# A change to a kernel

A Trainium2 kernel in raw Bass. Each change is traced through the code before it is run; then its result is given, and at the end why.

## The inputs

From the reference program:

~~~python
kernel_name = 'mk_perceiver_d1_seqx_r4_73dd31'
~~~

The reference program's inputs, by name, type and shape:

~~~text
x: float32 [1, 128, 512]
ctx_2048: float32 [1, 12544, 512]
mask_BxS2_ff1: float32 [1, 12544]
L0_xattn_Wq: float32 [512, 512]
L0_xattn_bq: float32 [512]
L0_xattn_Wk: float32 [512, 512]
L0_xattn_bk: float32 [512]
L0_xattn_Wv: float32 [512, 512]
L0_xattn_bv: float32 [512]
L0_xattn_Wqf: float32 [64, 32]
L0_xattn_Wkf: float32 [64, 32]
L0_xattn_Wo: float32 [512, 512]
L0_xattn_bo: float32 [512]
L0_attn_w_qkv: float32 [1536, 512]
L0_attn_w_swiglu: float32 [4096, 512]
L0_attn_w_out: float32 [512, 2048]
L0_ffn_w_router: float32 [2, 512]
L0_ffn_w_fc: float32 [2, 2048, 512]
L0_ffn_w_proj: float32 [2, 512, 2048]
~~~

## The kernel

This version passes the check below. Parts that the changes do not touch are left out, as marked.

~~~python
import concourse.bass as bass
from concourse import mybir
from contextlib import ExitStack
P = 128
D = 512
KC = D // P
NH = 16
HD = D // NH
FD = 64
NF = NH * FD
S_CTX = 12544
HALF = 256
CHUNK = 2 * HALF
TILES = CHUNK // P
# ... lines 15 to 20 stand in the diff
NPAIR = NF // P
PAIR = 2 * HD
JOBS = 4
DFF = 2048
LN_EPS = 1e-5
RMS_EPS = 1.1920929e-07
DEN_EPS = 1e-8
CUM_EPS = 1e-6
GK, GQ, GV = 0, 1, 2
# ... lines 30 to 50 left out
def perceiver_kernel(nc, x_in, ctx_in, mask_in, wq_in, bq_in, wk_in, bk_in, wv_in, bv_in, bdq_in, bdk_in,
# ... lines 52 to 55 left out
    with ctx:
# ... lines 57 to 80 left out
        wk_hi = sb("wk_hi", [P, KC, KC, P], f32r, phase)
        wk_lo = sb("wk_lo", [P, KC, KC, P], f32r, phase)
        ctx_raw = sb("ctx_raw", [P, KC, HALF], f32, phase)
        ctx_hi = sb("ctx_hi", [P, 2, KC, CHUNK], f32r, phase)
        ctx_lo = sb("ctx_lo", [P, 2, KC, CHUNK], f32r, phase)
        wv_hi = sb("wv_hi", [P, KC, D], f32r, phase)
        wv_lo = sb("wv_lo", [P, KC, D], f32r, phase)
        bd = sb("bd", [P, 2, P], f32r, phase)
        keys_2 = sb("keys_2", [P, 2, NPAIR, CHUNK], f32r, phase)
        fb = sb("fb", [P, 2, 2, P], f32, phase)
        kf = sb("kf", [P, 2, NPAIR, P], f32, phase)
# ... lines 92 to 144 left out
        def high(g):
# ... lines 146 to 156 left out
        z0_T = staged(3 * KC * D + D, D).rearrange("p (k t) -> p k t", k=KC)
        q_T = staged(3 * KC * D + 2 * D, D).rearrange("p (k t) -> p k t", k=KC)
        bdq = staged(3 * KC * D + 3 * D, GF)
        bdk = staged(3 * KC * D + 3 * D + GF, P)
        sum_src = [early[:, i * KC * D:(i + 1) * KC * D] for i in range(2)]
        side_ps = ctx.enter_context(nc.psum_tensor("side_ps", [P, NPAIR, 2 * P], f32))
        v_bank, *f_ps, k_bank = [side_ps[:, 2 * b:2 * b + 2, :].rearrange("p a c -> p (a c)") for b in range(4)]
        kv_ps = ctx.enter_context(nc.psum_tensor("kv_ps", [P, NPAIR, 2, P], f32))
        kv_bank = [kv_ps[:, 2 * b:2 * b + 2, :, :].rearrange("p a b c -> p (a b c)") for b in range(4)]
# ... lines 166 to 171 stand in the diff
        key_sum_ps = [f_ps[0][:, 0:D // 2], v_bank[:, 0:D // 2]]
        read_ps = kv_bank[0:2]
        sum_cols, turn_cols = slice(0, 2 * PAIR), slice(PAIR, PAIR + P)
        wide_ps, second_ps = kv_bank[0], kv_bank[2]
        half_ps = [kv_bank[3], kv_bank[1]]
        x_loaded = sem("x_loaded")
        ident_loaded = sem("ident_loaded")
        wk_loaded = [sem(f"wk_loaded{i}") for i in range(3)]
        ctxa_loaded = [sem("ctxa_loaded0"), sem("ctxa_loaded1")]
# ... lines 181 to 214 left out
        ctx_lo_ready = sem("ctx_lo_ready")
# ... lines 216 to 218 left out
        k_done = sem("k_done")
        k_hi_ready = sem("k_hi_ready")
        k_lo_ready = sem("k_lo_ready")
# ... lines 222 to 224 left out
        f_done = sem("f_done")
        fb_ready = sem("fb_ready")
        fsum_ready = sem("fsum_ready")
        kf_ready = sem("kf_ready")
        kf_hi_ready = sem("kf_hi_ready")
        kf_lo_ready = sem("kf_lo_ready")
        ksum_added = sem("ksum_added")
# ... lines 232 to 281 left out
        def wait_loaded(eng, g):
# ... lines 283 to 285 left out
            elif g < NG_EARLY:
# ... lines 287 to 289 left out
        def low_half(eng, g, h):
            eng.wait_ge(w_hi_ready, 2 * SPLIT.index(g) + h + 1)
            ks = slice(2 * h, 2 * h + 2)
            return eng.tensor_tensor(low(g)[:, ks, :], raw(g)[:, ks, :], high(g)[:, ks, :].bitcast(f32),
# ... lines 294 to 296 left out
        def _(sp):
# ... lines 298 to 310 left out
            def load_half(h):
                sp.wait_ge(ctx_lo_ready, 2 * h - 4)
# ... lines 313 to 320 left out
            with sp.Fori(4, 4 + NPIECE) as h:
# ... lines 322 to 327 left out
            with sp.Fori(4 + NPIECE, NH_CTX) as h:
                load_half(h)
            sp.wait_ge(k_done, KC * (LAST + 1))
# ... lines 331 to 340 left out
            sp.wait_ge(f_done, JOBS * NT)
# ... lines 342 to 362 left out
        def _(pool):
# ... lines 364 to 369 left out
                                   half[:, 0:1].to_broadcast([P, m]), ALU.pow).then_inc(rstd_ready, 1)
            def split_ctx_low(g, s, t, raw=ctx_raw):
                pool.wait_ge(ctx_hi_ready, g - TILES + 1)
                cols = slice(t * P, (t + 1) * P)
                pool.tensor_tensor(ctx_lo[:, s, :, cols], raw[:, :, t % 2 * P:(t % 2 + 1) * P],
                                   ctx_hi[:, s, :, cols].bitcast(f32), ALU.subtract).then_inc(ctx_lo_ready, 1)
            def add_features(n, t, first=False):
                pool.wait_ge(kf_ready, n + 1)
                pool.wait_ge(consts_set, 2) if first else pool.wait_ge(ksum_added, n)
# ... lines 379 to 384 stand in the diff
                    if t < splits:
                        split_ctx_low(n + 2 * TILES + t, s, t)
                    add_features(n + t, t)
            pool.wait_ge(consts_set, 2)
            rstd(1, 8, 1)
            pool.wait_ge(wv_hi_ready, 1)
            pool.tensor_tensor(wv_lo[:, KC // 2:KC, :], wv_raw[:, KC // 2:KC, :],
                               wv_hi[:, KC // 2:KC, :].bitcast(f32), ALU.subtract).then_inc(wv_lo_ready, 1)
            for t in range(TILES):
                split_ctx_low(TILES + t, 1, t, (ctx_raw, ctx_raw_b)[t // 2])
# ... lines 395 to 401 stand in the diff
            period(LAST - 2, 0, splits=LAST_TILES)
            period(LAST - 1, 1, splits=0)
            pool.wait_ge(k_done, KC * (LAST + 1))
            pool.memset(ones_bv[:, 0, :], 1.0).then_inc(kv_zero, 1)
            pool.memset(read_k[:, :, :, :], 0.0).then_inc(kv_zero, 1)
            add_features(NT - 2, 0)
            pool.wait_ge(row_sums_ready, 2 * KC)
            pool.wait_ge(v_done, NT)
            pool.tensor_copy(w_o[:, :, SUM], row_sums[:, 0, :]).then_inc(sums_placed, 1)
# ... lines 411 to 413 left out
            for i in range(2):
                pool.wait_ge(squares_ready, i + 1)
                pool.tensor_tensor(stat[:, 10 + i:11 + i], stat[:, 10 + i:11 + i], rms_eps[:, :], ALU.add)\
# ... lines 417 to 421 left out
            pool.tensor_scalar(stat[:, 17:18], stat[:, 8:9], 1.0, None, ALU.add).then_inc(z1_scale_ready, 1)
# ... lines 423 to 434 left out
            step(pool.tensor_tensor(logit[:, 0:2], logit[:, 0:2], logit[:, 2:4], ALU.add))
# ... lines 436 to 439 left out
            pool.tensor_tensor(logit[:, 5:6], logit[:, 2:3], logit[:, 3:4], ALU.add).then_inc(total_ready, 1)
            step(pool.tensor_scalar(logit[:, 6:7], logit[:, 2:3], logit[:, 3:4], None, ALU.is_ge))
            step(pool.tensor_scalar(logit[:, 7:8], logit[:, 6:7], -1.0, 1.0, ALU.mult, ALU.add))
# ... lines 443 to 447 left out
        def _(act):
# ... lines 449 to 451 left out
            act.activation(stat[:, 31:32], half[:, :], ACT.Copy)
            def split_ctx_high(h, s, t):
                act.wait_ge(ctx_loaded, 16 * (h - 2))
                split_tile_high(s, t)
            def split_tile_high(s, t, raw=ctx_raw):
                act.activation(ctx_hi[:, s, :, t * P:(t + 1) * P], raw[:, :, t % 2 * P:(t % 2 + 1) * P], ACT.Copy)\
                   .then_inc(ctx_hi_ready, 1)
            def keys_high(c, s, m, src, n):
                act.wait_ge(k_done, KC * c + m + 1)
                for h in range(2):
                    rows = slice(PAIR * h, PAIR * (h + 1))
                    act.activation(keys_2[rows, s, 2 * m + h, 0:n], src[rows, 0:n], ACT.Identity,
                                   bias=bias_cols[rows, KC + m:KC + m + 1]).then_inc(k_hi_ready, 1)
            def values_high(n, t, first, bank=v_bank):
                act.wait_ge(v_done, n + 1)
                if not first:
                    act.wait_ge(kv_done, n - 1)
                act.activation(v_2[:, t % 2, :, 0, :], bank[:, :].rearrange("p (j e) -> p j e", e=PAIR),
                               ACT.Copy).then_inc(v_hi_ready, 1)
            def features_share(n, i, first):
                job = JOBS * n + i
                act.wait_ge(f_done, job + 1)
                if not (first and i < 2):
                    act.wait_ge(fsum_ready, job - 1)
                act.activation(fb[:, i % 2, :, :], f_ps[i % 2][:, :].rearrange("p (j x f) -> p j x f", j=2, x=2)
                               [:, :, 1, :], ACT.Copy).then_inc(fb_ready, 1)
            def features_high(n, t):
                act.wait_ge(kf_ready, n + 1)
                act.activation(kf_2[:, t % 2, :, 0, :], kf[:, t % 2, :, :], ACT.Copy).then_inc(kf_hi_ready, 1)
            def features_high_half(t, b):
# ... lines 482 to 491 stand in the diff
                    split_ctx_high(*x)
                features_share(n, 2, False)
                features_share(n, 3, False)
                for k in keys:
                    keys_high(*k)
            def tile_before_last(n, t):
                features_high(n - 1, 1)
                for i in range(JOBS):
                    features_share(n, i, False)
                values_high(n, t, False)
            def tile_last(n, t):
                features_share(n, 0, False)
                features_high_half(0, 0)
                features_share(n, 1, False)
                features_high_half(0, 1)
                for i in (2, 3):
                    features_share(n, i, False)
                values_high(n, t, False, k_bank)
                for b in range(2):
                    features_high_half(1, b)
# ... lines 512 to 522 stand in the diff
                act.wait_ge(wk_loaded[i], 16)
                act.activation(wk_hi[:, wk_parts[i], :, :], wk_raw[:, wk_parts[i], :, :], ACT.Copy).then_inc(wk_hi_ready, 1)
            def split_ctx0_high(i):
                raw, ks, at = ctx0_parts[i]
                act.activation(ctx_hi[:, 0, ks, at:at + HALF], raw[:, ks, :], ACT.Copy).then_inc(ctx0_hi_ready, 1)
            split_wk_high(0)
            for i in range(2):
                act.wait_ge(ctxa_loaded[i], 16)
                split_ctx0_high(i)
# ... lines 532 to 537 left out
            act.activation(bd[:, 0, :], bdk, ACT.Copy).then_inc(bd_hi_ready, 1)
            act.wait_ge(bias_loaded, 32)
            for m in range(KC):
                keys_high(0, 0, m, k_first[m], CHUNK)
                if m == 0:
                    act.wait_ge(wv_loaded, 16)
                    act.activation(wv_hi[:, :, :], wv_raw, ACT.Copy).then_inc(wv_hi_ready, 1)
                if m == 1:
                    act.wait_ge(ctx_loaded, 16)
                    for t in (0, 1):
                        split_tile_high(1, t)
            act.wait_ge(ctx3_loaded, 16)
            for t in (2, 3):
# ... lines 551 to 558 stand in the diff
            period(LAST - 5, 1, pieces=1)
            period(LAST - 4, 0, pieces=2)
            period(LAST - 3, 1, pieces=3)
            period(LAST - 2, 0, splits=LAST_TILES)
            period(LAST - 1, 1, splits=0, keys=HALF)
            def weight_high(g, hs=range(2)):
                wait_loaded(act, g)
                if SPLIT.index(g) >= HIS:
                    act.wait_ge(group_used, SPLIT[SPLIT.index(g) - HIS] + 1)
                for h in hs:
                    weight_half(g, h)
            def weight_half(g, h):
                ks = slice(2 * h, 2 * h + 2)
                act.activation(high(g)[:, ks, :], raw(g)[:, ks, :], ACT.Copy).then_inc(w_hi_ready, 1)
            tile_before_last(NT - 2, 0)
            act.wait_ge(v_done, TILES * LAST)
# ... lines 575 to 578 left out
            for b in (2, 3):
                act.activation(kv_parts[:, 2 * b:2 * b + 2, :, :], kv_ps[:, 2 * b:2 * b + 2, :, :], ACT.Copy)\
                   .then_inc(kv_left[1], 1)
            act.wait_ge(kv_zero, 2)
            for b in range(2):
                act.wait_ge(kvT_done, b + 1)
                for h in (1, 0):
# ... lines 586 to 588 left out
                    act.activation(read_k[rows, js, 1, cols], side_ps[rows, js, cols], ACT.Copy).then_inc(ksum_ready, 1)
            act.wait_ge(v_done, NT)
            act.wait_ge(f_done, JOBS * NT)
            for b in range(2):
                act.wait_ge(actT_done, b + 1)
                act.activation(act_T[:, 2 * b:2 * b + 2, :], turn_ps[b][:, 0:2 * P].rearrange("p (k t) -> p k t", k=2),
                               ACT.Copy).then_inc(actT_ready, 1)
            weight_high(GU[0])
            def turned_high(n, b):
                act.wait_ge(actT_done, 2 * n - 1 + b)
                act.activation(act_hi[:, 2 * b:2 * b + 2, :], turn_ps[b][:, 0:2 * P].rearrange("p (k t) -> p k t", k=2),
                               ACT.Copy).then_inc(act_hi_ready, 1)
# ... lines 601 to 610 left out
            act.activation(wr_2[:, :, 0:2], w_router[:, :, :], ACT.Copy, scale=-1.0).then_inc(wr_hi_ready, 1)
# ... lines 612 to 632 left out
            def hidden_turned(n):
                act.wait_ge(hidT_done, n + 1)
                t = hid_hi[n % 2][:, :, :] if n in DOWNS else hid_T2[n % 2]
                act.activation(t, f_ps[n % 2][:, :].rearrange("p (k t) -> p k t", k=KC), ACT.Copy)\
# ... lines 637 to 656 left out
            for n in range(2 * nd):
                act.wait_ge(group_used, GF_[n] + 1)
                act.activation(gate[:, n % 2, :], k_ps[n % 2], ACT.Copy, scale=0.5).then_inc(fc_half_ready, 1)
# ... lines 660 to 663 left out
                if n == 0:
                    act.wait_ge(rstd_ready, 3)
                    act.wait_ge(logit_done, 1)
                    act.activation(logit[:, 0:4], v_ps[0][:, 0:4], ACT.Copy, scale=stat[:, 8:9]).then_inc(logit_scaled, 1)
# ... lines 668 to 679 left out
        def _(pe):
            def three(out_ps, st_hi, st_lo, mv_hi, mv_lo, start, stop, **kw):
                pe.matmul(out_ps, st_lo, mv_hi, start=start, stop=False, **kw)
                pe.matmul(out_ps, st_hi, mv_lo, start=False, stop=False, **kw)
                return pe.matmul(out_ps, st_hi, mv_hi, start=False, stop=stop, **kw)
            def keys_0(m, b, first=False):
                cols = slice(b * HALF, (b + 1) * HALF)
                for k in range(KC):
                    if first and k % 2 == 0:
                        pe.wait_ge(ctx0_lo_ready, 2 * b + k // 2 + 1)
                    last = three(k_first[m][:, cols], wk_hi[:, m, k, :], wk_lo[:, m, k, :], ctx_hi[:, 0, k, cols],
                                 ctx_lo[:, 0, k, cols], k == 0, k == KC - 1)
                if b == 1:
                    last.then_inc(k_done, 1)
            def keys(c, s, m, jobs, n=CHUNK, apart=False):
                pe.wait_ge(ctx_lo_ready, TILES * (c - 1) + n // P)
                pe.wait_ge(k_lo_ready, 2 * (KC * c + m))
                for k in range(KC):
                    last = three(k_bank[:, 0:n], wk_hi[:, m, k, :], wk_lo[:, m, k, :],
                                 ctx_hi[:, s, k, 0:n], ctx_lo[:, s, k, 0:n], k == 0, k == KC - 1)
                    if k == KC - 1:
                        last.then_inc(k_done, 1)
                    if apart:
                        if k % 2 == 0:
                            feature_job(*jobs[k // 2])
                    elif k == 0:
                        for job in jobs:
                            feature_job(*job)
            def value_step(n, s, t, k, bank=v_bank):
                last = three(bank[:, :], ctx_hi[:, s, k, t * P:(t + 1) * P], ctx_lo[:, s, k, t * P:(t + 1) * P],
# ... lines 710 to 712 left out
            def values(n, s, t, jobs):
                for job in jobs:
                    feature_job(*job)
                pe.wait_ge(v_lo_ready, n)
                for k in range(KC):
                    value_step(n, s, t, k)
            def values_last(n, s, t, jobs):
                pe.wait_ge(v_lo_ready, n - t)
                if t == 1:
                    pe.wait_ge(k_lo_ready, 2 * KC * (LAST + 1))
                for k in range(KC):
                    value_step(n, s, t, k, k_bank if t else v_bank)
                    feature_job(*jobs[k])
            def values_0(jobs):
                pe.wait_ge(wv_lo_ready, 2)
                pe.wait_ge(k_lo_ready, 4)
                value_step(0, 0, 0, 0)
                feature_job(*jobs[0])
                value_step(0, 0, 0, 1)
                value_step(0, 0, 0, 2)
                pe.wait_ge(q_ready, 1)
                for j in range(NPAIR):
                    last = pe.matmul(kv_bank[j // 4][:, (j % 4) * P:(j % 4 + 1) * P], bdq[:, (j % 2) * P:(j % 2 + 1) * P],
                                     q_T[:, j // 2, :], start=True, stop=True)
                    if j % 4 == 3:
# ... lines 738 to 743 stand in the diff
                if not (first and t == 0 and i < 2):
                    pe.wait_ge(fsum_ready, JOBS * n + i - 1)
                for j in (2 * i, 2 * i + 1):
                    last = pe.matmul(f_ps[i % 2][:, (j % 2) * 2 * P:(j % 2 + 1) * 2 * P],
                                     keys_2[:, s, j, t * P:(t + 1) * P], bd[:, :, :].rearrange("p x f -> p (x f)"),
                                     start=True, stop=True)
                last.then_inc(f_done, 1)
            def key_values(n, t, first=False):
                pe.wait_ge(v_lo_ready, n + 1)
                pe.wait_ge(kf_lo_ready, n + 1)
                for j in range(NPAIR):
                    last = key_value(j, t, first and j % 2 == 0, False)
                last.then_inc(kv_done, 1)
# ... lines 757 to 761 left out
            def feature_sums(part, js):
                for j in js:
                    last = pe.matmul(side_ps[:, j, sum_cols].rearrange("p (x e) -> p x e", e=PAIR),
                                     kf[:, 1, j, :] if part else ksum_acc[:, j * P:(j + 1) * P],
# ... lines 766 to 768 left out
            def period_0():
                for t in range(TILES):
                    jobs = [(0, 0, t, t, i, True) for i in range(JOBS)]
                    if t == 0:
                        values_0(jobs)
                    else:
                        values(t, 0, t, jobs[0:2])
                    keys(1, 1, t, jobs[2:4], apart=t == 0)
                    if t == 1:
                        pe.wait_ge(qf_ready, 2)
# ... lines 779 to 789 stand in the diff
                n = TILES * c
                for t in range(LAST_TILES):
                    values_last(n + t, s, t, [(c, s, n + t, t, i) for i in range(JOBS)])
                    if t == 0:
                        key_values(n - 1, 1)
                def key_values_half(t, b, stop):
                    pe.wait_ge(kf_lo_ready, NT - 1 + 2 * t + b)
                    for j in range(b * NPAIR // 2, (b + 1) * NPAIR // 2):
                        last = key_value(j, t, False, stop)
                    return last
                pe.wait_ge(ksum_added, NT - 1)
# ... lines 801 to 805 left out
                pe.wait_ge(fsum_ready, JOBS * NT - 1)
                feature_sums(0, (2, 3))
                key_values_half(0, 1, False).then_inc(kv_done, 1)
                pe.wait_ge(fsum_ready, JOBS * NT)
                feature_sums(0, (4, 5))
                pe.wait_ge(kf_ready, NT)
                feature_sums(1, range(4))
                pe.wait_ge(kf_ready, NT + 1)
# ... lines 814 to 819 left out
            def keep_warm(n, by=None, of=None):
                for _ in range(n):
                    pe.matmul(k_bank[:, :], ident[:, :] if by is None else by, x_sb[:, :] if of is None else of,
                              start=True, stop=True)
            def transposes(ps, src):
                for k in range(KC):
                    last = pe.transpose(ps[:, k * P:(k + 1) * P], src[:, k * P:(k + 1) * P], ident[:, :])
# ... lines 827 to 837 left out
            def hi_hi(g, ps, x, cols, ks=range(KC)):
                wait_high(g)
                for k in ks:
                    pe.matmul(ps, x[:, k, :], high(g)[:, k, cols], start=k == 0, stop=False)
            def hi_lo(g, ps, x, cols, ks=range(KC)):
                for k in ks:
                    if k % 2 == 0:
                        wait_low(g, k // 2)
                    pe.matmul(ps, x[:, k, :], low(g)[:, k, cols], start=False, stop=False)
            def lo_hi(g, ps, x, cols, stop, ks=range(KC)):
                for k in ks:
                    last = pe.matmul(ps, x[:, k, :], high(g)[:, k, cols], start=False, stop=stop and k == KC - 1)
                return last
            full = slice(0, D)
            def group(g, ps):
                hi_hi(g, ps, act_hi, full)
                hi_lo(g, ps, act_hi, full)
                lo_hi(g, ps, act_lo, full, True).then_inc(group_used, 1)
# ... lines 856 to 860 left out
            def group_turning(g, ps, n, src, logits=None):
                pe.wait_ge(act_hi_ready, 2 * (n - 2) + 1)
                hi_hi(g, ps, act_hi, full, (0, 1))
                hi_lo(g, ps, act_hi, full, (0,))
                turn_half(n, 1, src)
                hi_lo(g, ps, act_hi, full, (1,))
                pe.wait_ge(actT_ready, 2 * n - 1)
                lo_hi(g, ps, act_lo, full, False, (0, 1))
                pe.wait_ge(act_hi_ready, 2 * (n - 2) + 2)
                hi_hi(g, ps, act_hi, full, (2, 3))
                hi_lo(g, ps, act_hi, full, (2, 3))
# ... lines 872 to 874 left out
                lo_hi(g, ps, act_lo, full, True, (2, 3)).then_inc(group_used, 1)
            def two_halves(outs, x, w, done, ready, between, n, src):
                with_sum, rest = slice(SUM, SUM + 1 + D // 2), slice(SUM + 1 + D // 2, SUM + 1 + D)
                def product(ps, cols, k):
                    return pe.matmul(ps, x[:, k, :], w[:, k, cols], start=k == 0, stop=k == KC - 1)
# ... lines 880 to 898 left out
            for m in range(KC):
                keys_0(m, 1, m == 0)
                if m == 0:
                    pe.wait_ge(ident_loaded, 16)
                    pe.wait_ge(z0_ready, 2)
                    transposes(f_ps[0], z0).then_inc(z0T_done, 1)
            pe.wait_ge(z0T_ready, 1)
            pe.wait_ge(wq_loaded, 32)
            for m in range(KC):
                for k in range(KC):
                    last = pe.matmul(f_ps[1][:, m * P:(m + 1) * P], wq[:, k, m * P:(m + 1) * P],
                                     z0_T[:, k, :], start=k == 0, stop=k == KC - 1)
# ... lines 911 to 921 stand in the diff
                for j in js:
                    for x in range(xs):
                        last = pe.matmul(side_ps[:, j, turn_cols], kv_parts[:, j, x, :], ident[:, :],
                                         is_transpose=True, start=False, stop=x == xs - 1, skip_group_check=True)
                return last
            def read_out(b):
                pe.wait_ge(kv_k_ready, 2 * b + 2)
                pe.wait_ge(ksum_ready, 2 * b + 2)
                for j in range(4 * b, 4 * b + 4):
# ... lines 931 to 955 left out
            for k in range(KC):
                if k == 2:
                    key_sum(0)
                last = pe.matmul(k_ps[0], act_lo[:, k, :], high(GQ)[:, k, :], start=False, stop=k == KC - 1)
# ... lines 960 to 975 left out
            def hidden_turn(n):
# ... lines 977 to 981 left out
                transposes(f_ps[n % 2], hid[:, n % 2, :]).then_inc(hidT_done, 1)
# ... lines 983 to 986 left out
            def hidden_down_split(n, g, first, last_one):
# ... lines 988 to 990 left out
                for ps, cols in down_outs(g, last_one):
                    for x, w, low_w in ((hid_hi, high(g), False), (hid_hi, low(g), True), (hid_lo, high(g), False)):
                        if x is hid_lo:
                            pe.wait_ge(hidT_lo_ready, i + 1)
                        for k in range(KC):
                            if low_w and k % 2 == 0:
                                wait_low(g, k // 2)
                            last = pe.matmul(ps, x[n % 2][:, k, :], w[:, k, cols],
                                             start=(first or last_one) and x is hid_hi and not low_w and k == 0,
# ... lines 1000 to 1030 left out
            for n in range(2 * nd + 2):
                if n == 0:
                    group_turning(GF_[0], k_ps[0], 4, x1, logits)
                elif n < 2 * nd:
# ... lines 1035 to 1042 left out
        def _(dve):
# ... lines 1044 to 1048 left out
            def moments_of(src):
                link(dve.bn_stats(stat[:, 0:6], src))
                link(dve.bn_aggr(stat[:, 6:8], stat[:, 0:6]))
                dve.tensor_scalar(stat[:, 8:9], stat[:, 7:8], LN_EPS, None, ALU.add).then_inc(var_ready, 1)
# ... lines 1053 to 1057 left out
            def keys_low(c, s, m, src, n):
                for h in range(2):
                    dve.wait_ge(k_hi_ready, 2 * (KC * c + m) + h + 1)
                    rows, other = slice(PAIR * h, PAIR * (h + 1)), slice(PAIR * (1 - h), PAIR * (2 - h))
                    dve.scalar_tensor_tensor(
                        out=keys_2[other, s, 2 * m + h, 0:n], in0=src[rows, 0:n],
                        scalar=bias_cols[rows, KC + m:KC + m + 1],
                        in1=keys_2[rows, s, 2 * m + h, 0:n].bitcast(f32), op0=ALU.add, op1=ALU.subtract)\
                       .then_inc(k_lo_ready, 1)
            def values_low(n, t, bank=v_bank):
                dve.wait_ge(v_hi_ready, n + 1)
                dve.tensor_tensor(v_2[:, t % 2, :, 1, :], bank[:, :].rearrange("p (j e) -> p j e", e=PAIR),
                                  v_2[:, t % 2, :, 0, :].bitcast(f32), ALU.subtract).then_inc(v_lo_ready, 1)
            def features_sum(n, t, i, first):
                if i == 0 and not first:
                    dve.wait_ge(ksum_added, n - 1)
                    dve.wait_ge(kf_lo_ready, n - 1)
                dve.wait_ge(fb_ready, JOBS * n + i + 1)
                dve.tensor_tensor(kf[:, t % 2, 2 * i:2 * i + 2, :],
                                  f_ps[i % 2][:, :].rearrange("p (j x f) -> p j x f", j=2, x=2)[:, :, 0, :],
                                  fb[:, i % 2, :, :], ALU.add).then_inc(fsum_ready, 1)
            def masked_features(n, t):
                dve.wait_ge(fsum_ready, JOBS * n + JOBS)
                dve.tensor_scalar(kf[:, t % 2, :, :], kf[:, t % 2, :, :], 0.0, mask[:, bass.ds(n, 1)], ALU.max,
                                  ALU.mult)\
                   .then_inc(kf_ready, 1)
            def features_low(n, t):
                dve.wait_ge(kf_hi_ready, n + 1)
                dve.tensor_tensor(kf_2[:, t % 2, :, 1, :], kf[:, t % 2, :, :], kf_2[:, t % 2, :, 0, :].bitcast(f32),
                                  ALU.subtract)\
                   .then_inc(kf_lo_ready, 1)
            def features_low_half(t, b):
                js = slice(b * NPAIR // 2, (b + 1) * NPAIR // 2)
                dve.wait_ge(kf_hi_ready, NT - 1 + 2 * t + b)
                dve.tensor_tensor(kf_2[:, t, js, 1, :], kf[:, t, js, :], kf_2[:, t, js, 0, :].bitcast(f32),
                                  ALU.subtract).then_inc(kf_lo_ready, 1)
            def masked_features_last(b):
                js = slice(b * NPAIR // 2, (b + 1) * NPAIR // 2)
# ... lines 1096 to 1107 stand in the diff
                    features_sum(n, t, i, False)
                masked_features(n, t)
                for k in keys:
                    keys_low(*k)
            def low_pieces(a, b):
                for g, h in PIECES[a:b]:
                    low_half(dve, g, h).then_inc(w_lo_ready, 1)
            def tile_before_last(n, t):
                for i in range(2):
                    features_sum(n, t, i, False)
                features_low(n - 1, 1)
                for i in range(2, JOBS):
                    features_sum(n, t, i, False)
                masked_features(n, t)
                values_low(n, t)
            def tile_last(n, t):
# ... lines 1124 to 1130 left out
                masked_features_last(1)
                features_low_half(1, 0)
                values_low(n, t, k_bank)
                features_low_half(1, 1)
            def qkv_low(i):
                g, k = BEFORE[i // KC], i % KC
                dve.wait_ge(qkv_hi_ready, i + 1)
                dve.tensor_tensor(low(g)[:, k, :], raw(g)[:, k, :], high(g)[:, k, :].bitcast(f32), ALU.subtract)\
                   .then_inc(qkv_lo_ready, 1)
# ... lines 1140 to 1146 stand in the diff
                        row_sum(sums, t)
# ... lines 1148 to 1154 stand in the diff
                    dve.tensor_scalar(qf_T[:, 4 * b:4 * b + 4, :], kv_bank[b].rearrange("p (k t) -> p k t", k=4),
                                      0.0, None, ALU.max).then_inc(qf_ready, 1)
            def wk_low(i):
                dve.wait_ge(wk_hi_ready, i + 1)
                dve.tensor_tensor(wk_lo[:, wk_parts[i], :, :], wk_raw[:, wk_parts[i], :, :],
                                  wk_hi[:, wk_parts[i], :, :].bitcast(f32), ALU.subtract).then_inc(wk_lo_ready, 1)
            def ctx0_low(i):
                raw, ks, at = ctx0_parts[i]
                dve.wait_ge(ctx0_hi_ready, i + 1)
                dve.tensor_tensor(ctx_lo[:, 0, ks, at:at + HALF], raw[:, ks, :],
                                  ctx_hi[:, 0, ks, at:at + HALF].bitcast(f32), ALU.subtract).then_inc(ctx0_lo_ready, 1)
# ... lines 1166 to 1176 left out
            dve.tensor_tensor(bd[:, 1, :], bdk, bd[:, 0, :].bitcast(f32), ALU.subtract)\
               .then_inc(bd_lo_ready, 1)
            dve.wait_ge(bias_loaded, 32)
            keys_low(0, 0, 0, k_first[0], CHUNK)
            dve.wait_ge(z0T_done, 1)
            dve.tensor_copy(z0_T, f_ps[0][:, :].rearrange("p (k t) -> p k t", k=KC)).then_inc(z0T_ready, 1)
            dve.wait_ge(wv_hi_ready, 1)
            dve.tensor_tensor(wv_lo[:, 0:KC // 2, :], wv_raw[:, 0:KC // 2, :],
                              wv_hi[:, 0:KC // 2, :].bitcast(f32), ALU.subtract).then_inc(wv_lo_ready, 1)
            for m in (1, 2):
                keys_low(0, 0, m, k_first[m], CHUNK)
            dve.wait_ge(q_done, 1)
            for m in range(KC):
                last = dve.tensor_scalar(q_T[:, m, :], f_ps[1][:, m * P:(m + 1) * P], bias_cols[:, m:m + 1],
                                         None, ALU.add)
            last.then_inc(q_ready, 1)
            keys_low(0, 0, 3, k_first[3], CHUNK)
# ... lines 1194 to 1205 stand in the diff
            qkv_low(3 * KC - 1)
            period(LAST - 2, 0)
            period(LAST - 1, 1, keys=HALF)
            tile_before_last(NT - 2, 0)
            tile_last(NT - 1, 1)
            dve.wait_ge(kv_done, NT)
            dve.tensor_reduce(kv_parts[:, 0:4, 0, :], kv_ps[:, 0:4, :, :].rearrange("p j x f -> p j f x"), AX.X, ALU.add)\
               .then_inc(kv_left[0], 1)
            dve.wait_ge(tail_small_loaded, 16 * 4)
            link(dve.scalar_tensor_tensor(out=x1[:, :], in0=x_sb[:, :], scalar=1.0, in1=bo[:, :], op0=ALU.mult,
                                          op1=ALU.add, accum_out=stat[:, 14:15]))
            dve.wait_ge(kv_zero, 2)
            for b in range(2):
                dve.wait_ge(kvT_done, b + 1)
                parts = side_ps[:, 4 * b:4 * b + 4, turn_cols].rearrange("p j (x e) -> p j e x", x=2)
                for h in range(2):
# ... lines 1222 to 1224 left out
                    dve.tensor_reduce(read_k[rows, js, 0, cols], parts[rows, :, cols, :], AX.X, ALU.add)                       .then_inc(kv_k_ready, 1)
            for b, cols in enumerate(halves):
# ... lines 1227 to 1229 left out
                link(dve.tensor_scalar(rden[:, hs].rearrange("p (j h) -> p j h", h=2), read[:, 1, :, :, 0], DEN_EPS, None,
                                       ALU.add))
# ... lines 1232 to 1238 left out
            def centered(n, ps, waits, col):
                waits[0]()
                link(dve.tensor_scalar(stat[:, col:col + 1], ps[0][:, 0:1], stat[:, 14:15], -1.0 / D, ALU.add, ALU.mult))
                for b, cols in enumerate(halves):
                    if b == 1:
                        waits[1]()
                    dve.scalar_tensor_tensor(out=x1[:, cols], in0=ps[b][:, 1 - b:1 - b + D // 2],
                                             scalar=stat[:, col:col + 1], in1=x1[:, cols], op0=ALU.add, op1=ALU.add)\
# ... lines 1247 to 1259 left out
            dve.tensor_scalar(stat[:, 8:9], stat[:, 7:8], LN_EPS, None, ALU.add)
            link(dve.tensor_scalar(stat[:, 9:10], stat[:, 7:8], 1.0 + RMS_EPS, RMS_EPS * LN_EPS, ALU.mult, ALU.add))
# ... lines 1262 to 1294 left out
            def hidden_low(n):
                dve.wait_ge(hidT_ready, n + 1)
                dve.tensor_tensor(hid_lo[n % 2][:, :, :], f_ps[n % 2][:, :].rearrange("p (k t) -> p k t", k=KC),
# ... lines 1298 to 1310 left out
            def wide_added(g, ps=wide_ps, scale=1.0, **kw):
                dve.wait_ge(group_used, g + 1)
                link(dve.scalar_tensor_tensor(out=x1[:, :], in0=ps, scalar=scale, in1=x1[:, :], op0=ALU.mult,
                                              op1=ALU.add, **kw))
# ... lines 1315 to 1317 left out
            dve.tensor_scalar(stat[:, 8:9], stat[:, 7:8], LN_EPS, None, ALU.add).then_inc(var_ready, 1)
# ... lines 1319 to 1337 left out
            for b, cols in enumerate(halves):
# ... lines 1339 to 1342 left out
                dve.scalar_tensor_tensor(out=hid[:, 0, cols], in0=half_ps[b][:, 0:D // 2], scalar=weight[1],
                                         in1=x1[:, cols], op0=ALU.mult, op1=ALU.add).then_inc(out_ready, 1)
# ... lines 1345 to 1395 left out
~~~

## The check

Each version is built for the chip and then run in the instruction-level simulator with its race detector on. The run must end, and the outputs must be finite and agree with the reference within bounds. A version can fail by a data race, a semaphore race, a deadlock, NaN or inf, wrong values, a read of memory that it has not written, or a refusal by the build. The simulator fills memory that was never written with NaN and refuses most reads of bytes that still belong to an earlier tile.

## Change 1, to the kernel above

~~~diff
--- before.py
+++ after.py
@@ -15,6 +15,7 @@
 NH_CTX = S_CTX // HALF
 LAST = NH_CTX // 2
 LAST_TILES = NH_CTX % 2 * (HALF // P)
+BURST = LAST - 7
 NT = S_CTX // P
 GRP = P // HD
 GF = GRP * FD
@@ -166,6 +167,8 @@
         k_first = [k_bank, v_bank, kv_bank[2], kv_bank[3]]
         k_ps, v_ps = [k_bank[:, :], v_bank[:, :]], [kv_bank[1], kv_bank[2]]
         turn_ps = [kv_bank[3], f_ps[1]]
+        def burst_banks(t):
+            return [f_ps[0], k_bank, f_ps[1], f_ps[0]] if t % 2 else [f_ps[0], f_ps[1], k_bank, f_ps[0]]
         o_ps = [v_bank, kv_bank[1]]
         val_ps = [kv_bank[1][:, 0:D // 2], kv_bank[2][:, 0:D // 2]]
         sum_ps = [f_ps[1][:, 0:D // 2], kv_bank[0][:, 0:D // 2]]
@@ -379,6 +382,13 @@
                 pool.tensor_tensor(ksum_acc[:, :].rearrange("p (j f) -> p j f", f=P),
                                    ksum_acc[:, :].rearrange("p (j f) -> p j f", f=P), kf[:, t % 2, :, :], ALU.add)\
                     .then_inc(ksum_added, 1)
+            def period_burst(c, s):
+                n = TILES * c
+                for t in range(TILES):
+                    pool.wait_ge(kf_ready, n + t + 1)
+                    split_ctx_low(n + 2 * TILES + t, s, t)
+                    pool.wait_ge(kf_lo_ready, n + t + 1)
+                    add_features(n + t, t)
             def period(c, s, splits=TILES):
                 n = TILES * c
                 for t in range(TILES):
@@ -395,7 +405,10 @@
             for t in range(TILES):
                 split_ctx_low(2 * TILES + t, 0, t)
                 add_features(t, t, first=t == 0)
-            with pool.Fori(1, LAST - 3, 2) as c:
+            with pool.Fori(1, BURST, 2) as c:
+                period_burst(c, 1)
+                period_burst(c + 1, 0)
+            with pool.Fori(BURST, LAST - 3, 2) as c:
                 period(c, 1)
                 period(c + 1, 0)
             period(LAST - 3, 1)
@@ -482,10 +495,30 @@
                 act.wait_ge(kf_ready, NT - 1 if t == 0 else NT + b)
                 js = slice(b * NPAIR // 2, (b + 1) * NPAIR // 2)
                 act.activation(kf_2[:, t, js, 0, :], kf[:, t, js, :], ACT.Copy).then_inc(kf_hi_ready, 1)
-            def tile(n, t, first=False, keys=(), splits=()):
+            def burst_share(n, t, i):
+                act.wait_ge(f_done, JOBS * n + i + 1)
+                act.wait_ge(fsum_ready, JOBS * n + i - 1)
+                both = burst_banks(t)[i].rearrange("p (j x f) -> p j x f", j=2, x=2)
+                last = act.activation(fb[:, i % 2, :, :], both[:, :, 1, :], ACT.Copy)
+                if i == 1:
+                    act.wait_ge(ksum_added, n - 1)
+                    act.wait_ge(kf_lo_ready, n - 1)
+                    last = act.activation(kf[:, t % 2, 2:4, :], both[:, :, 0, :], ACT.Copy)
+                last.then_inc(fb_ready, 1)
+            def tile_burst(n, t, keys, splits=()):
+                burst_share(n, t, 0)
+                burst_share(n, t, 1)
+                values_high(n, t, False)
+                burst_share(n, t, 2)
+                burst_share(n, t, 3)
+                for x in splits:
+                    split_ctx_high(*x)
+                features_high(n, t)
+                keys_high(*keys)
+            def tile(n, t, first=False, keys=(), splits=(), former=True):
                 for i in range(2):
                     features_share(n, i, first and t == 0)
-                if not (first and t == 0):
+                if former and not (first and t == 0):
                     features_high(n - 1, t - 1)
                 values_high(n, t, first)
                 for x in splits:
@@ -512,11 +545,17 @@
             def qkv_high(i):
                 g, k = BEFORE[i // KC], i % KC
                 act.activation(high(g)[:, k, :], raw(g)[:, k, :], ACT.Copy).then_inc(qkv_hi_ready, 1)
-            def period(c, s, splits=TILES, keys=CHUNK, pieces=0):
+            def period_burst(c, s):
+                n = TILES * c
+                for t in range(TILES):
+                    tile_burst(n + t, t, (c + 1, 1 - s, t, burst_banks(t)[1], CHUNK),
+                               splits=((2 * c + 4 + t // 2, s, t),))
+            def period(c, s, splits=TILES, keys=CHUNK, pieces=0, behind_burst=False):
                 n = TILES * c
                 for t in range(TILES):
                     tile(n + t, t, keys=((c + 1, 1 - s, t, k_bank, keys),),
-                         splits=((2 * c + 4 + t // 2, s, t),) if t < splits else ())
+                         splits=((2 * c + 4 + t // 2, s, t),) if t < splits else (),
+                         former=t > 0 or not behind_burst)
                     if pieces:
                         qkv_high(TILES * (pieces - 1) + t)
             def split_wk_high(i):
@@ -551,8 +590,12 @@
                 split_tile_high(1, t, ctx_raw_b)
             for t in range(TILES):
                 tile(t, t, first=t < 2, keys=((1, 1, t, k_bank, CHUNK),), splits=((4 + t // 2, 0, t),))
-            with act.Fori(1, LAST - 5, 2) as c:
-                period(c, 1)
+            features_high(TILES - 1, TILES - 1)
+            with act.Fori(1, BURST, 2) as c:
+                period_burst(c, 1)
+                period_burst(c + 1, 0)
+            for c in range(BURST, LAST - 5, 2):
+                period(c, 1, behind_burst=c == BURST)
                 period(c + 1, 0)
             act.wait_ge(early_loaded, 16 * NPIECE)
             act.wait_ge(row_sums_ready, 2 * KC)
@@ -738,6 +781,28 @@
                         last.then_inc(qf_done, 1)
                 feature_job(*jobs[1])
                 value_step(0, 0, 0, 3)
+            def burst_job(c, s, n, t, i):
+                if t == 0:
+                    pe.wait_ge(k_lo_ready, 2 * (KC * c + i + 1))
+                if i == 0:
+                    pe.wait_ge(fsum_ready, JOBS * n)
+                if i == 2:
+                    pe.wait_ge(k_lo_ready, 2 * (KC * (c + 1) + t))
+                if i == 3:
+                    pe.wait_ge(fsum_ready, JOBS * n + 1)
+                ps = burst_banks(t)[i]
+                for j in (2 * i, 2 * i + 1):
+                    last = pe.matmul(ps[:, (j % 2) * 2 * P:(j % 2 + 1) * 2 * P],
+                                     keys_2[:, s, j, t * P:(t + 1) * P], bd[:, :, :].rearrange("p x f -> p (x f)"),
+                                     start=True, stop=True)
+                last.then_inc(f_done, 1)
+            def burst_keys(c, s, n, m):
+                pe.wait_ge(ctx_lo_ready, TILES * c)
+                pe.wait_ge(fb_ready, JOBS * n + 2)
+                for k in range(KC):
+                    last = three(burst_banks(m)[1], wk_hi[:, m, k, :], wk_lo[:, m, k, :],
+                                 ctx_hi[:, s, k, :], ctx_lo[:, s, k, :], k == 0, k == KC - 1)
+                last.then_inc(k_done, 1)
             def feature_job(c, s, n, t, i, first=False):
                 if t == 0:
                     pe.wait_ge(k_lo_ready, 2 * (KC * c + i + 1))
@@ -779,11 +844,29 @@
                         pe.wait_ge(k_lo_ready, 2 * KC)
                     if t > 0:
                         key_values(t - 1, t + 1, first=t == 1)
-            def period(c, s, n_keys=CHUNK):
+            def period_burst(c, s):
+                n = TILES * c
+                for t in range(TILES):
+                    for i in (0, 1):
+                        burst_job(c, s, n + t, t, i)
+                    key_values(n + t - 1, t + 1)
+                    for i in (2, 3):
+                        burst_job(c, s, n + t, t, i)
+                    burst_keys(c + 1, 1 - s, n + t, t)
+                    if t < TILES - 1:
+                        values(n + t + 1, s, t + 1, ())
+                    else:
+                        values(n + t + 1, 1 - s, 0, ())
+            def period(c, s, n_keys=CHUNK, behind_burst=False):
                 n = TILES * c
                 for t in range(TILES):
                     jobs = [(c, s, n + t, t, i) for i in range(JOBS)]
-                    values(n + t, s, t, jobs[0:2])
+                    if t == 0 and behind_burst:
+                        pe.wait_ge(fsum_ready, JOBS * n)
+                        for job in jobs[0:2]:
+                            feature_job(*job)
+                    else:
+                        values(n + t, s, t, jobs[0:2])
                     keys(c + 1, 1 - s, t, jobs[2:4], n_keys)
                     key_values(n + t - 1, t + 1)
             def period_last(c, s):
@@ -911,11 +994,14 @@
             last.then_inc(q_done, 1)
             pe.wait_ge(bd_lo_ready, 1)
             period_0()
-            with pe.Fori(1, LAST - 3, 2) as c:
-                period(c, 1)
-                period(c + 1, 0)
-            period(LAST - 3, 1)
-            period(LAST - 2, 0)
+            values(TILES, 1, 0, ())
+            with pe.Fori(1, BURST, 2) as c:
+                period_burst(c, 1)
+                period_burst(c + 1, 0)
+            period(BURST, 1, behind_burst=True)
+            with pe.Fori(BURST + 1, LAST - 1, 2) as c:
+                period(c, 0)
+                period(c + 1, 1)
             period(LAST - 1, 1, HALF)
             period_last(LAST, 0)
             def turned_pairs(js, xs):
@@ -1096,12 +1182,29 @@
                 dve.wait_ge(fsum_ready, JOBS * (NT - 1) + 2 * b + 2)
                 dve.tensor_scalar(kf[:, 1, js, :], kf[:, 1, js, :], 0.0, mask[:, NT - 1:NT], ALU.max, ALU.mult)\
                    .then_inc(kf_ready, 1)
-            def tile(n, t, first=False, keys=()):
+            def burst_sum(n, t, i):
+                if i == 0:
+                    dve.wait_ge(ksum_added, n - 1)
+                    dve.wait_ge(kf_lo_ready, n - 1)
+                dve.wait_ge(fb_ready, JOBS * n + i + 1)
+                sums = kf[:, t % 2, 2 * i:2 * i + 2, :]
+                high = burst_banks(t)[i].rearrange("p (j x f) -> p j x f", j=2, x=2)[:, :, 0, :]
+                dve.tensor_tensor(sums, sums if i == 1 else high, fb[:, i % 2, :, :], ALU.add).then_inc(fsum_ready, 1)
+            def tile_burst(n, t, keys):
+                burst_sum(n, t, 0)
+                burst_sum(n, t, 1)
+                values_low(n, t)
+                burst_sum(n, t, 2)
+                burst_sum(n, t, 3)
+                masked_features(n, t)
+                features_low(n, t)
+                keys_low(*keys)
+            def tile(n, t, first=False, keys=(), former=True):
                 features_sum(n, t, 0, first)
                 features_sum(n, t, 1, False)
                 if first and t == 0:
                     queries_out()
-                else:
+                elif former:
                     features_low(n - 1, t - 1)
                 values_low(n, t)
                 for i in range(2, JOBS):
@@ -1140,7 +1243,11 @@
             def row_sum(i, k):
                 dve.tensor_reduce(row_sums[:, i, k:k + 1], sum_src[i][:, k * D:(k + 1) * D], AX.X, ALU.add)\
                    .then_inc(row_sums_ready, 1)
-            def period(c, s, keys=CHUNK, pieces=0, sums=None):
+            def period_burst(c, s):
+                n = TILES * c
+                for t in range(TILES):
+                    tile_burst(n + t, t, (c + 1, 1 - s, t, burst_banks(t)[1], CHUNK))
+            def period(c, s, keys=CHUNK, pieces=0, sums=None, behind_burst=False):
                 n = TILES * c
                 for t in range(TILES):
                     if sums is not None:
@@ -1148,7 +1255,7 @@
                     i = TILES * (pieces - 1) + t
                     if pieces and i:
                         qkv_low(i - 1)
-                    tile(n + t, t, keys=((c + 1, 1 - s, t, k_bank, keys),))
+                    tile(n + t, t, keys=((c + 1, 1 - s, t, k_bank, keys),), former=t > 0 or not behind_burst)
             def queries_out():
                 for b in range(2):
                     dve.wait_ge(qf_done, b + 1)
@@ -1194,12 +1301,13 @@
             dve.wait_ge(mask_loaded, 16)
             for t in range(TILES):
                 tile(t, t, first=t < 2, keys=((1, 1, t, k_bank, CHUNK),))
-            with dve.Fori(1, LAST - 7, 2) as c:
-                period(c, 1)
-                period(c + 1, 0)
+            features_low(TILES - 1, TILES - 1)
+            with dve.Fori(1, BURST, 2) as c:
+                period_burst(c, 1)
+                period_burst(c + 1, 0)
             dve.wait_ge(sums_loaded, 16 * 2)
             for i in range(2):
-                period(LAST - 7 + i, 1 - i, sums=i)
+                period(LAST - 7 + i, 1 - i, sums=i, behind_burst=i == 0)
             period(LAST - 5, 1, pieces=1)
             period(LAST - 4, 0, pieces=2)
             period(LAST - 3, 1, pieces=3)
~~~

### Trace

1. Hunks in order.
   - `BURST = LAST - 7`.
   - `burst_banks(t)`: even t gives f0, f1, k, f0; odd t gives f0, k, f1, f0.
   - Pool: `period_burst`, which waits on `kf_ready` and `kf_lo_ready` around the ctx_lo split, and a loop divided at BURST.
   - Activation queue: `burst_share`, `tile_burst` (touching `fb`, `kf`, `kf_2`), flag `former`, one added `features_high(TILES - 1, ...)`, loop division.
   - Tensor queue: `burst_job`, `burst_keys`, `period_burst`, `behind_burst`, one added `values(TILES, 1, 0, ())`, new loop bounds.
   - Vector queue: `burst_sum`, `tile_burst`, `former`, one added `features_low`, the loop's calls now `period_burst`.

2. Constants. NH_CTX = 12544/256 = 49, LAST = 24, LAST_TILES = 1·2 = 2, NT = 98, BURST = 17, KC = TILES = JOBS = 4.

3. Bank reuse inside a burst tile, taken at n=4, t=0 (c=1).
   - Job 0 goes to f0 after `fsum_ready >= JOBS * n` = 16, so every sum of tile 3 has been taken.
   - Job 1 goes to f1, covered by the same wait.
   - Job 2 goes to k_bank after `k_lo_ready >= 2 * (KC * (c + 1) + t)` = 16, which is keys (1, m=3) drained.
   - Job 3 returns to f0 after `fsum_ready` 17, so job 0 has been summed.
   - `burst_keys` overwrites f1 after `fb_ready >= JOBS * n + 2` = 18, raised by the second activation of share 1, the one that copies the high half to `kf`.
   
   At t=1, job 1 takes k_bank (held by job 2 of t=0, covered by fsum 20). Job 2 takes f1, held by keys m=0, covered by `k_lo_ready` 2·(8+1) = 18. A middle trip, c=9, t=2, repeats the even pattern. No two writers meet a reader without a wait.

4. Does the Vector engine read `fb[:, 1]` and `kf[:, t % 2, 2:4]` too early for i=1? `last.then_inc(fb_ready, 1)` sits on the later of two activations on one queue, and the Trainium skill's PSUM page calls ScalarE's queue strict FIFO and has engine-attached updates fire on completion. The sum waits on that count. The activation into `kf` first waits `ksum_added >= n - 1` and `kf_lo_ready >= n - 1`, so tile n-2's readers on Pool and Vector have finished. The Activation queue's own earlier `kf` read, in tile n-2's `features_high`, is covered by the same `kf_lo_ready` wait, since Vector's `features_low` there had waited for its `kf_hi_ready`. This closes.

5. Do the burst tiles wait in a ring? Values for tile n are issued one tile earlier, after `v_lo_ready` n; `values_high(n)` needs `v_done` n+1 and `kv_done` n-1, both earlier. `key_values(n-1)` needs `v_lo_ready` n and `kf_lo_ready` n, supplied by the former tile's `features_low(n, t)` or, at n=4, by the added `features_low(3, 3)`. `burst_keys` needs ctx_lo of chunk c+1, split during the previous chunk. Pool's split for c+2 waits on `kf_ready` of the same tile, which comes from sums not dependent on that split. No ring appears.

6. ctx_hi overwrite: `split_ctx_high` for chunk c+2 writes slot s, columns of tile t, after `values_high(n)` on the same queue has waited for `v_done` n+1; the keys of chunk c finished a period earlier. The lookahead `values(n + t + 1, 1 - s, 0, ())` at t=3 reads the other slot, whose ctx_lo was waited for in `burst_keys`. This holds.

7. Handover at chunk 17. Values 68 were issued ahead by the burst, so `behind_burst` skips them on the Tensor queue and substitutes `fsum_ready >= 272`. `former=False` skips the feature split already done at tile 67, on Activation and Vector alike. The counts match.

8. Chunk coverage by queue after the burst.
   - Pool: `Fori(17, 21, 2)` gives 17..20, then 21, 22, 23.
   - Activation: `range(17, 19, 2)` gives 17, 18, then 19..23.
   - Vector: 17, 18 by `LAST - 7 + i`, then 19..23.
   - Tensor: `period(BURST, 1, ...)` gives 17; then `pe.Fori(BURST + 1, LAST - 1, 2)` is (18, 23, 2).
   
   Is the end exclusive? The old `Fori(1, LAST - 3, 2)` was followed by `period(LAST - 3, 1)`, which settles that it is. The values are therefore 18, 20, 22, and the body runs `period(c, 0)` and `period(c + 1, 1)`: chunks 18 to 23. The kept line `period(LAST - 1, 1, HALF)` then names chunk 23 again. So the loop contains a full-width period for chunk 23 that no other queue has.

9. Follow that period(23, 1) with n_keys = CHUNK. At t=0 it issues values 92 and jobs 0 and 1, then calls `keys(24, 0, 0, ..., 512)`, whose first line is `pe.wait_ge(ctx_lo_ready, TILES * (c - 1) + n // P)` = 4·23 + 4 = 96.

10. Total increments of `ctx_lo_ready`, all from `split_ctx_low` on Pool:
   - 4 for chunk 1 and 4 for chunk 2;
   - 4 each in periods 1 to 21, 84 in all;
   - 2 in `period(LAST - 2, 0, splits=LAST_TILES)`;
   - 0 in `period(LAST - 1, 1, splits=0)`.
   
   The sum is 94. It agrees with NT - 4 = 94 and with the HALF call, which waits for 92 + 2 = 94. The value 96 is never reached, because the last chunk has two tiles only.

11. Could the trip count rescue it? If the odd span 5 were rounded down to two trips, chunk 22 would be missing on the Tensor queue, and the kept period(23) would wait for `fsum_ready` counts of chunk 22's tiles that never come. That also stops.

12. Weighing: the burst's bank exchange, the riskiest new access being keys into `burst_banks(m)[1]`, is covered by `fb_ready`. The Tensor queue stops at the 96 wait on every schedule, after which Activation and Vector wait for `k_done` and `f_done` that do not arrive. No earlier race was found. The forecast is a hang.

Verdict before the run: it deadlocks (chance of passing: 3 in 100).

### Result

The version deadlocked.

~~~text
DeadlockException: Deadlock detected!
simulate(): machine quiescent with 10 timeline(s) still parked — deadlock:
  The program has branches, so an instruction said to be still to come may never run.
  Core 0: PE is stuck at I-5900 (FusedRegOps, just before kernel.py:725): ctx_lo_ready (Sem141) is 94 and must be >= 96. Everything found on this core that adds to it has run; PL I-438 (TensorTensor, kernel.py:377) is the last in program order.
  Core 0: DVE is stuck at I-5460 (TensorTensor, kernel.py:1162): fb_ready (Sem152) is 370 and must be >= 371. ACT I-1543 (Activation, kernel.py:489) would add 1, but comes 1 instruction after I-1542, where ACT is stuck; 21 more instructions would add to it.
  Core 0: SP is stuck at I-123 (DMACopy, kernel.py:334): k_done (Sem145) is 96 and must be >= 100. PE I-2996 (Matmult, kernel.py:727) adds 1 on each pass of its loop, and PE is stuck in that loop at I-5900; 11 more instructions would add to it.
  Core 0: ACT is stuck at I-1542 (EventSemaphore, just before kernel.py:489): f_done (Sem151) is 370 and must be >= 371. PE I-2935 (Matmult, kernel.py:812) adds 1 on each pass of its loop, and PE is stuck in that loop at I-5900; 55 more instructions 
~~~

## Trying a fix

Steps 8 to 10 found this fault. PE is the queue that must see `ctx_lo_ready` >= 96 and sees 94; `fb_ready` 370 and `k_done` 96 are the waits of DVE and SP behind it. The loop's third trip caused it. PE must cover chunks 18 to 22 once each.

~~~diff
--- before.py
+++ after.py
@@ -1000,7 +1000,8 @@
                 period_burst(c + 1, 0)
             period(BURST, 1, behind_burst=True)
-            with pe.Fori(BURST + 1, LAST - 1, 2) as c:
+            with pe.Fori(BURST + 1, LAST - 2, 2) as c:
                 period(c, 0)
                 period(c + 1, 1)
+            period(LAST - 2, 0)
             period(LAST - 1, 1, HALF)
             period_last(LAST, 0)
~~~

The loop now runs for 18 and 20, covering chunks 18 to 21; `period(LAST - 2, 0)` takes 22 and the HALF period alone takes 23, whose key waits need 94. Slots keep their parity. The failing run already carried PE through the bursts, the handover and chunk 22, so those waits can be met. What remains is the unexercised tail with `period_last`, a race reported only late, or wrong values from the bank exchange; the tail's own lines are unchanged. Chance of passing: 91 in 100.

The patched version passed the check.

The run confirms that the loop bound was the fault and that the tail, unexercised until then, completes with no race reported; the patched version was not run on a chip. The patch cures the fault and gives up nothing of the burst, its banks or its lookahead. Peeling `period(BURST + 1, 0)` and looping over pairs from chunk 19 up to chunk 22 would mend the same place.

## Why change 1 failed

The rule is the code's own count: a wait must not exceed all the increments that the program ever makes to its semaphore. In this kernel the Tensor queue therefore has to run each chunk as often, and make its keys at the same width, as the queues that supply and consume it.

Before the change, `pe.Fori(1, LAST - 3, 2)` ended with chunk 20, and the peeled calls ran 21 and 22 at full width and 23 at HALF, once each. That kept the key waits within what Pool supplies for a last chunk of two tiles.

A chip would hang too (not run): the Trainium skill's page on debugging hangs names unsatisfiable semaphore waits as a cause.

The trace in hindsight. The forecast was right, and by the real cause. Steps 8 to 10 decided it, and they hold.

Step 11, a side case, says that the kept period(23) "would wait for `fsum_ready` counts of chunk 22's tiles". The first unmet wait there would be `k_lo_ready`: 2·(4·23 + 1) = 186, against 184 available.

Step 12 says "Activation and Vector wait for `k_done` and `f_done`". The message has ACT at `f_done`, but DVE at `fb_ready`; the queue held at `k_done` is SP.

In the message, `k_done` is 96, which is four increments for each of chunks 0 to 23. That fits exclusive loop ends and shows that c = 22 was taken, since the keys of chunk 23 are made in the period of chunk 22. The bound 23 alone would not tell an exclusive end from an inclusive one, because a step of 2 from 18 never lands on it. The bank exchange in steps 3 to 7 is unchanged in the patched version, which passed.

To carry over. When a loop is re-bounded on one of several queues that count on each other, list the chunks each queue runs, peeled calls included, and compare the largest wait with the total of increments, especially where the last chunk is shorter.
